# Pre-activation block: windowed local attention followed by modulated deformable 3x3 convolution

A Trainium2 kernel in Tile, and a series of changes to it. Each change is traced through the code, then its result is given.

For each image, `attention` normalises the chunks of `image`, runs the local attention on them and adds the result back. `prepare` then normalises again, writes a padded pixel table to DRAM with `to_table`, and computes sampling indices and weights in `positions`. The main loop gathers two adjacent table entries per sample on the Pool queue, weights the four corners on the Scalar and Vector engines, transposes the sums and multiplies them by `w_conv` on the Tensor engine. The generator `fronts` mixes the steps of the next image into this loop. Under `tc.manual_schedule` the four compute engines keep the traced order, and Tile adds the semaphores from its record of tile accesses and slots.

## The inputs

The reference program's inputs, by name, type and shape:

~~~text
x: float32 [8, 256, 64, 64]
L0_conv_w_qkv: float32 [768, 256]
L0_conv_w_kg: float32 [36, 192]
L0_conv_b_kg: float32 [36]
L0_conv_alpha: float32 []
L0_conv_beta: float32 []
L0_conv_w_proj: float32 [256, 256]
L1_conv_w_off: float32 [27, 256, 3, 3]
L1_conv_b_off: float32 [27]
L1_conv_w: float32 [256, 256, 3, 3]
~~~

## The kernel

This version passes the check below.

~~~python
from contextlib import ExitStack
import numpy as np
import concourse.bass as bass
import concourse.tile as tile
from concourse import mybir
from concourse._compat import with_exitstack
F32 = mybir.dt.float32
I32 = mybir.dt.int32
AF = mybir.ActivationFunctionType
ALU = mybir.AluOpType
AX = mybir.AxisListType
PSUM = bass.MemoryType.PSUM
DRAM = bass.MemoryType.DRAM
P = 128
C = 256
NT = C // P
H = W = 64
L = H * W
WP = W + 2
R = 8
N = R * W
NB = N // P
NC = H // R
KK = 9
HEADS = 4
NOM = 27
ENTRIES = (H + 2) * WP + 1
ES = 2 * C
TJ = 6
TP = R * WP // TJ
T = 8
KT = T + 2
NK = KT * KT
TC = W // T
NH = 2
GROUP = 8
EPS = 1e-5
SLOTS = NC * KK
BLOCKS = SLOTS * NB
SUM_AHEAD = 6
SCALE_AHEAD = SUM_AHEAD + 2
GATHERS = 10
LEAD = SUM_AHEAD + GATHERS
STEPS = 2 * SLOTS
STEPS_AHEAD = 12
STEPS_FIRST = 7 + 1
@with_exitstack
def preact_kernel(ctx: ExitStack, tc: tile.TileContext, a: dict, out: bass.AP):
    nc = tc.nc
    x = a["x"]
    B = x.shape[0]
    const = ctx.enter_context(tc.tile_pool(name="const", bufs=1))
    dram = ctx.enter_context(tc.tile_pool(name="dram", bufs=1, space=DRAM))
    image = const.tile([P, NT, L], F32, tag="x", name="x")
    kept = [dram.tile([P, NT, L], F32, tag=f"x1{i}", name=f"x1{i}") for i in range(2)]
    sources = x.rearrange("b (t p) l -> b p t l", p=P)
    def load_chunk(b, c, queue=nc.sync):
        s = slice(c * N, (c + 1) * N)
        queue.dma_start(image[:, :, s], sources[b][:, :, s])
    def const_tile(name, shape, queue=nc.scalar):
        t = const.tile(shape, F32, tag=name, name=name)
        queue.dma_start(t, a[name])
        return t
    for c in (0, 2, 4, 6, 7):
        load_chunk(0, c)
    gp = ctx.enter_context(tc.tile_pool(name="gp", bufs=GATHERS))
    w_qkv = [gp.tile([96, 4, C], F32, tag="g", name=f"w_qkv{i}") for i in range(2)]
    for i in range(2):
        nc.scalar.dma_start(w_qkv[i], a["w_qkv"][:, 4 * i : 4 * i + 4, :])
    w_kgT = gp.tile([96, 8, KK], F32, tag="g", name="w_kgT")
    nc.scalar.dma_start(w_kgT, a["w_kgT"])
    for c in (1, 3, 5):
        load_chunk(0, c, nc.scalar)
    alpha = const_tile("alpha", [P, 1])
    gmat = const_tile("gmat", [P, P])
    bkg = const_tile("bkg", [P, 1])
    w_qkvT = const_tile("w_qkvT", [P, NT, 3 * C])
    ident = const_tile("ident", [P, P])
    near_k = const_tile("near_k", [P, NK])
    spread = const_tile("spread", [P, NK], nc.sync)
    near = const_tile("near", [NK, T * T], nc.sync)
    turn_y = const_tile("turn_y", [P, 3, KK], nc.sync)
    turn_x = const_tile("turn_x", [P, 3, 3], nc.sync)
    beta = const_tile("beta", [P, 1], nc.sync)
    w_projT = const_tile("w_projT", [P, NT, C], nc.sync)
    w_off = const_tile("w_off", [P, NT, KK, 32], nc.sync)
    b_off = const_tile("b_off", [P, 1], nc.sync)
    base = const_tile("base", [P, NC * NB, 2 * KK], nc.sync)
    eps = const.tile([P, 1], F32, tag="eps", name="eps")
    nc.vector.memset(eps, EPS)
    one = const.tile([P, 1], F32, name="one")
    nc.vector.memset(one, 1.0)
    wts2 = []
    for i in range(2):
        t = const.tile([P, NB, HEADS, 32], F32, tag=f"wts{i}", name=f"wts{i}")
        nc.vector.memset(t, 0.0)
        wts2.append(t)
    xns = [const.tile([P, NT, R + 2, WP], F32, tag=f"xn{i}", name=f"xn{i}") for i in range(3)]
    for t in xns:
        nc.gpsimd.memset(t, 0.0)
    kt = const.tile([P, NT, R + 2, WP], F32, tag="k", name="k")
    vt = const.tile([P, NT, TC, KT, KT], F32, tag="v", name="v")
    nc.gpsimd.memset(kt, 0.0)
    nc.gpsimd.memset(vt, 0.0)
    w_effT = const.tile([P, NT, P // 2], F32, tag="w_effT", name="w_effT")
    nc.vector.memset(w_effT, 0.0)
    zero = gp.tile([P, 4 * C], F32, tag="g", name="zero")[:, :ES]
    nc.vector.memset(zero, 0.0)
    tables = []
    for i in range(min(2, B)):
        t = dram.tile([ENTRIES, ES], F32, tag=f"table{i}", name=f"table{i}")
        tables.append(t)
        nc.sync.dma_start(t[:WP], zero[:WP])
        for o in range(H * WP, ENTRIES, P):
            n = min(P, ENTRIES - o)
            nc.sync.dma_start(t[o : o + n], zero[:n])
    w_conv = const_tile("w_conv", [P, NT, KK, C], nc.sync)
    p1 = ctx.enter_context(tc.tile_pool(name="p1", bufs=1))
    p2 = ctx.enter_context(tc.tile_pool(name="p2", bufs=2))
    wp = ctx.enter_context(tc.tile_pool(name="wp", bufs=4))
    ps_a = ctx.enter_context(tc.tile_pool(name="ps_a", bufs=4, space=PSUM))
    ps_t = ctx.enter_context(tc.tile_pool(name="ps_t", bufs=2, space=PSUM))
    ps_o = ctx.enter_context(tc.tile_pool(name="ps_o", bufs=NT, space=PSUM))
    def psum_a(name):
        return ps_a.tile([P, 512], F32, tag="a", name=name)
    class Norm:
        def __init__(self, stats, name):
            self.name = name
            self.mv = mv = p1.tile([P, NT, 2], F32, tag="mv", name=f"mv_{name}")
            for ct in range(NT):
                nc.vector.bn_aggr(mv[:, ct, :], stats[:, ct].rearrange("p c s -> p (c s)"))
        def means(self):
            mv, name = self.mv, self.name
            ps = psum_a(f"gn_{name}")
            nc.tensor.matmul(ps[:, 0:NT], gmat, mv[:, :, 0], start=True, stop=True)
            self.gn = gn = p2.tile([P, 2, NT], F32, tag="gn", name=f"gn_{name}")
            nc.vector.tensor_copy(gn[:, 0, :], ps[:, 0:NT])
            self.d = d = p1.tile([P, NT], F32, tag="gnd", name=f"gnd_{name}")
            nc.vector.tensor_sub(d, mv[:, :, 0], gn[:, 0, :])
            nc.vector.tensor_mul(d, d, d)
            nc.vector.tensor_add(d, d, mv[:, :, 1])
        def ready(self):
            gn, name = self.gn, self.name
            ps = psum_a(f"gv_{name}")
            nc.tensor.matmul(ps[:, 0:NT], gmat, self.d, start=True, stop=True)
            std = p1.tile([P, NT], F32, tag="gns", name=f"gns_{name}")
            nc.scalar.activation(std, ps[:, 0:NT], AF.Sqrt, bias=eps)
            nc.vector.reciprocal(gn[:, 1, :], std)
            return gn
    def folded():
        ps = psum_a("eff")[:, : NT * HEADS * KK].rearrange(
            "p (c h k) -> p c h k", c=NT, h=HEADS
        )
        for ct in range(NT):
            for h in range(HEADS):
                for i in range(2):
                    nc.tensor.matmul(
                        ps[:, ct, h, :],
                        w_qkv[h // 2][:, 2 * (h % 2) + i, ct * P : (ct + 1) * P],
                        w_kgT[:, 2 * h + i, :],
                        start=(i == 0),
                        stop=(i == 1),
                    )
        return ps
    def fold(ps):
        for ct in range(NT):
            nc.vector.tensor_scalar(
                w_effT[:, ct, 0 : HEADS * KK],
                ps[:, ct].rearrange("p h k -> p (h k)"),
                alpha,
                None,
                ALU.mult,
            )
        nc.vector.tensor_scalar(bkg, bkg, alpha, None, ALU.mult)
    def normed(xt, gn, c, at, above=None, cts=range(NT)):
        xn = xns[at]
        lo, hi = max(0, R * c - 1), min(H, R * c + R + 1)
        if above is not None:
            kept = 2 if c + 1 < NC else 1
            lo += kept
            nc.vector.tensor_scalar(
                xn[:, :, 0:kept, 1 : W + 1],
                xns[above][:, :, R : R + kept, 1 : W + 1],
                one,
                None,
                ALU.mult,
            )
        if c == 0 and 0 in cts:
            nc.vector.memset(xn[:, :, 0, :], 0.0)
        if c == NC - 1 and 0 in cts:
            nc.vector.memset(xn[:, :, R + 1, :], 0.0)
        even = lo + (hi - lo) // 2 * 2
        for a, b in [(lo, even)] + [(even, hi)] * (even < hi):
            o = a - (R * c - 1)
            for ct in cts:
                nc.vector.tensor_scalar(
                    xn[:, ct, o : o + b - a, 1 : W + 1],
                    xt[:, ct, a * W : b * W].rearrange("p (r w) -> p r w", w=W),
                    gn[:, 0, ct : ct + 1],
                    gn[:, 1, ct : ct + 1],
                    ALU.subtract,
                    ALU.mult,
                )
        return xn
    def strided(t, step, n, offset, size):
        ap = [list(d) for d in t.ap]
        return bass.AP(
            tensor=t.tensor, offset=t.offset + offset, ap=[ap[0], [step, n], *ap[1:-1], [1, size]]
        )
    def window(t, ct, k):
        dy, dx = divmod(k, 3)
        if ct is None:
            return t[:, :, dy : dy + R, dx : dx + W]
        return t[:, ct, dy : dy + R, dx : dx + W]
    stats0: dict = {}
    norm0: dict = {}
    def first_stats(b, c):
        if c == 0:
            stats0[b] = p2.tile([P, NT, NC, 6], F32, tag="stats0", name=f"stats0_{b}")
        for ct in range(NT):
            nc.vector.bn_stats(
                stats0[b][:, ct, c, :], image[:, ct, c * N : (c + 1) * N]
            )
        if c == NC - 1:
            norm0[b] = Norm(stats0[b], f"0_{b}")
    class Attention:
        G = NB * HEADS
        def __init__(self, b, c, xn, stats):
            self.c, self.u, self.xn, self.stats = c, f"{b}_{c}", xn, stats
            self.xt, self.b = image, b
        def q(self, m):
            if m == 0:
                self.qt = p1.tile([P, NT, N], F32, tag="q", name=f"q_{self.u}")
            ps = psum_a(f"psq_{self.u}_{m}")
            for ct in range(NT):
                nc.tensor.matmul(
                    ps,
                    w_qkvT[:, ct, m * P : (m + 1) * P],
                    window(self.xn, ct, 4),
                    start=(ct == 0),
                    stop=(ct == NT - 1),
                )
            nc.scalar.copy(
                self.qt[:, m].rearrange("p (t y x) -> p y t x", y=T, x=T),
                ps.rearrange("p (y t x) -> p y t x", y=T, x=T),
            )
        def carry_k(self):
            if self.c + 1 < NC:
                nc.scalar.copy(kt[:, :, 0:2, :], kt[:, :, R : R + 2, :])
        def carry_v(self):
            if self.c + 1 < NC:
                nc.scalar.copy(
                    vt[:, :, :, 0:2, :].rearrange("p c t y x -> p (c t) (y x)"),
                    vt[:, :, :, R : R + 2, :].rearrange("p c t y x -> p (c t) (y x)"),
                )
        def keyed(self, which, m, to):
            for lo, hi in [(0, 2)] * (self.c == 0) + [(2, R + 2)]:
                ps = psum_a(f"ps{'qkv'[which]}_{self.u}_{lo}_{m}")
                o = which * C + m * P
                for ct in range(NT):
                    nc.tensor.matmul(
                        ps[:, : (hi - lo) * W],
                        w_qkvT[:, ct, o : o + P],
                        self.xn[:, ct, lo:hi, 1 : W + 1],
                        start=(ct == 0),
                        stop=(ct == NT - 1),
                    )
                to(lo, hi, ps[:, : (hi - lo) * W].rearrange("p (r w) -> p r w", w=W))
        def k(self, m):
            self.keyed(
                1, m, lambda lo, hi, ps: nc.scalar.copy(kt[:, m, lo:hi, 1 : W + 1], ps)
            )
        def v(self, m):
            def to(lo, hi, ps):
                nc.scalar.copy(
                    vt[:, m, 1 : TC - 1, lo:hi, :], strided(ps, T, TC - 2, T - 1, KT)
                )
                nc.scalar.copy(
                    strided(vt[:, m, 0, lo:hi, :], (TC - 1) * NK - 1, 2, 1, KT - 1),
                    strided(ps, W - KT + 1, 2, 0, KT - 1),
                )
            self.keyed(2, m, to)
        def products(self, jj):
            if jj == 0:
                self.qk = p1.tile([P, NB, NT, 2, NK], F32, tag="qk", name=f"qk_{self.u}")
            qk = self.qk
            self.both = both = [psum_a(f"qk_{self.u}_{jj}_{h}") for h in range(2)]
            for ct in range(NT):
                for j in range(2):
                    for t in range(2):
                        o = 2 * (2 * jj + j) + t
                        for h in range(2):
                            r = slice(64 * h, 64 * h + 64)
                            n = (2 * j + ct) * NK
                            nc.tensor.matmul(
                                both[h][64 * t : 64 * t + 64, n : n + NK],
                                self.qt[r, ct, o * T * T : (o + 1) * T * T],
                                kt[r, ct, :, T * o : T * o + KT],
                                start=True,
                                stop=True,
                            )
            o = 4 * (jj + 1) * T * T
            holds[:] = [self.qt[:, NT - 1, o - 1 : o]]
        def masked(self, jj):
            for h in range(2):
                nc.vector.tensor_mul(
                    self.qk[:, 2 * jj : 2 * jj + 2, :, h, :],
                    self.both[h][:, : 4 * NK].rearrange("p (j c k) -> p j c k", j=2, c=NT),
                    near_k.unsqueeze(1).unsqueeze(1).to_broadcast([P, 2, NT, NK]),
                )
        def logits_1(self):
            G = self.G
            qk = self.qk.rearrange("p j c h (y x) -> p (j c h y) x", x=KT)
            by = p1.tile([P, G * KT, 3], F32, tag="tw", name=f"by_{self.u}")
            nc.vector.tensor_reduce(
                by, qk[:, :, 0:9].rearrange("p g (a x) -> p g x a", x=3), AX.X, ALU.add
            )
            nc.vector.tensor_add(by[:, :, 0], by[:, :, 0], qk[:, :, 9])
            self.by = by.rearrange("p (g y) x -> p g (y x)", y=KT)
        def logits_2(self):
            G, by = self.G, self.by
            self.lt = lt = p1.tile([P, G, KK], F32, tag="lt", name=f"lt_{self.u}")
            nc.vector.tensor_reduce(
                lt, by[:, :, 0:27].rearrange("p g (a k) -> p g k a", k=KK), AX.X, ALU.add
            )
            nc.vector.tensor_add(lt[:, :, 0:3], lt[:, :, 0:3], by[:, :, 27:30])
        def generated(self):
            ps = psum_a(f"gen_{self.u}")
            for ct in range(NT):
                nc.tensor.matmul(
                    ps[64 * ct : 64 * ct + 64, :],
                    w_effT[:, ct],
                    window(self.xn, ct, 4),
                    start=True,
                    stop=True,
                )
            self.gs = gs = p1.tile([P, N], F32, tag="gs", name=f"gs_{self.u}")
            nc.scalar.activation(
                gs.rearrange("p (t y x) -> p y t x", y=T, x=T),
                ps.rearrange("p (y t x) -> p y t x", y=T, x=T),
                AF.Identity,
                bias=bkg,
            )
        def turned(self):
            ps = psum_a(f"gt_{self.u}")
            for j in range(NB):
                nc.tensor.transpose(
                    ps[:, j * P : (j + 1) * P], self.gs[:, j * P : (j + 1) * P], ident
                )
            self.gt = ps
        def summed(self):
            ps, n = self.gt, HEADS * KK
            self.kb = kb = p1.tile([P, self.G, KK], F32, tag="kb", name=f"kb_{self.u}")
            nc.vector.tensor_reduce(
                kb.rearrange("p (j h) k -> p j (h k)", j=NB),
                ps.rearrange("p (j c k) -> p j k c", j=NB, c=NT)[:, :, 0:n],
                AX.X,
                ALU.add,
            )
        def softmax_1(self):
            G, u, lt = self.G, self.u, self.lt
            mx = p1.tile([P, G], F32, tag="mx", name=f"mx_{u}")
            nc.vector.tensor_reduce(mx, lt, AX.X, ALU.max)
            nc.vector.tensor_sub(lt, lt, mx.unsqueeze(2).to_broadcast([P, G, KK]))
            nc.scalar.activation(lt, lt, AF.Exp)
        def softmax_2(self):
            G, e = self.G, self.lt
            sm = p1.tile([P, G], F32, tag="sm", name=f"sm_{self.u}")
            nc.vector.tensor_reduce(sm, e, AX.X, ALU.add)
            nc.vector.reciprocal(sm, sm)
            nc.vector.tensor_mul(e, e, sm.unsqueeze(2).to_broadcast([P, G, KK]))
        def twisted(self):
            G, kb, u = self.G, self.kb, self.u
            tw = p1.tile([P, G, 3, KK], F32, tag="tw", name=f"tw_{u}")
            nc.vector.tensor_mul(
                tw,
                kb.unsqueeze(2).to_broadcast([P, G, 3, KK]),
                turn_y.unsqueeze(1).to_broadcast([P, G, 3, KK]),
            )
            nc.vector.tensor_reduce(
                kb.rearrange("p g (a x) -> p g a x", a=3),
                tw.rearrange("p g a (y x) -> p g a x y", y=3),
                AX.X,
                ALU.add,
            )
            tw = p1.tile([P, G * 3, 3, 3], F32, tag="tw", name=f"tx_{u}")
            nc.vector.tensor_mul(
                tw,
                kb.rearrange("p g (a x) -> p (g a) x", a=3)
                .unsqueeze(2)
                .to_broadcast([P, G * 3, 3, 3]),
                turn_x.unsqueeze(1).to_broadcast([P, G * 3, 3, 3]),
            )
            nc.vector.tensor_reduce(
                kb.rearrange("p g (a c) -> p (g a) c", c=3), tw, AX.X, ALU.add
            )
        def softmax_3(self):
            nc.vector.scalar_tensor_tensor(
                wts2[self.c % 2].rearrange("p j h k -> p (j h) k")[:, :, 0:KK],
                self.lt,
                beta,
                self.kb,
                ALU.mult,
                ALU.add,
            )
        def weights(self):
            ps = psum_a(f"w_{self.u}")
            for j in range(NB):
                nc.tensor.transpose(
                    ps[:, j * P : (j + 1) * P],
                    wts2[self.c % 2][:, j].rearrange("p h k -> p (h k)"),
                    ident,
                )
            self.wsb = p1.tile([P, N], F32, tag="gs", name=f"wsb_{self.u}")
            nc.scalar.copy(self.wsb, ps)
        def spread_weights(self):
            self.wk = []
            for h in range(HEADS):
                ps = psum_a(f"wk_{self.u}_{h}")
                nc.tensor.matmul(
                    ps[:NK],
                    spread[32 * h : 32 * h + KK],
                    self.wsb[32 * h : 32 * h + KK],
                    start=True,
                    stop=True,
                )
                wk = p2.tile([NK, N], F32, tag="wk", name=f"wk_{self.u}_{h}", bufs=HEADS)
                nc.vector.tensor_mul(
                    wk.rearrange("p (t n) -> p t n", n=T * T),
                    ps[:NK].rearrange("p (t n) -> p t n", n=T * T),
                    near.unsqueeze(1).to_broadcast([NK, TC, T * T]),
                )
                self.wk.append(wk)
        def keys(self, i):
            self.vk = p1.tile([NK, TC // NH, C], F32, tag="vk", name=f"vk_{self.u}_{i}")
            for j in range(TC // NH // 2):
                ps = psum_a(f"vk_{self.u}_{i}_{j}")
                for t in range(2):
                    o = TC // NH * i + 2 * j + t
                    for ct in range(NT):
                        nc.tensor.transpose(
                            ps[:NK, t * C + ct * P : t * C + (ct + 1) * P],
                            vt[:, ct, o].rearrange("p y x -> p (y x)"),
                            ident,
                        )
                nc.scalar.copy(
                    self.vk[:, 2 * j : 2 * j + 2, :].rearrange("p t c -> p (t c)"), ps[:NK]
                )
        def weighted(self, i):
            n = N // NH
            if i == 0:
                self.acc = p1.tile([P, NT, N], F32, tag="q", name=f"acc_{self.u}")
            av = psum_a(f"av_{self.u}_{i}").rearrange("p (m n) -> p m n", m=NT)
            for g in range(2):
                for t in range(TC // NH):
                    for h in range(2):
                        o = 64 * (2 * g + h)
                        nc.tensor.matmul(
                            av[64 * h : 64 * h + 64, g, t * T * T : (t + 1) * T * T],
                            self.vk[:, t, o : o + 64],
                            self.wk[2 * g + h][:, i * n + t * T * T : i * n + (t + 1) * T * T],
                            start=True,
                            stop=True,
                        )
            nc.scalar.copy(self.acc[:, :, i * n : (i + 1) * n], av)
            holds[:] = [self.vk[:, TC // NH - 1, C - 1 : C]]
        def project(self, m):
            ps = psum_a(f"proj_{self.u}_{m}")
            for ct in range(NT):
                nc.tensor.matmul(
                    ps,
                    w_projT[:, ct, m * P : (m + 1) * P],
                    self.acc[:, ct].rearrange("p (t y x) -> p y t x", y=T, x=T),
                    start=(ct == 0),
                    stop=(ct == NT - 1),
                )
            return ps
        def add(self, m, ps):
            x1 = self.xt[:, m, self.c * N : (self.c + 1) * N]
            nc.vector.tensor_add(x1, ps, x1)
        def second_stats(self):
            for ct in range(NT):
                nc.vector.bn_stats(
                    self.stats[:, ct, self.c, :],
                    self.xt[:, ct, self.c * N : (self.c + 1) * N],
                )
            if self.b + 1 == B:
                return
            s = slice(self.c * N, (self.c + 1) * N)
            nc.sync.dma_start(kept[self.b % 2][:, :, s], self.xt[:, :, s])
    def attention(b):
        xt = image
        first, only = b == 0, b + 1 == B
        jobs, due[:] = due[:], []
        gn = norm0[b]
        gn.means()
        for job in jobs[:1]:
            job()
        stats = p2.tile([P, NT, NC, 6], F32, tag="stats", name=f"stats1_{b}")
        yield None
        gn = gn.ready()
        yield None
        xn = normed(xt, gn, 0, 2)
        for job in jobs[1:2]:
            job()
        yield None
        d = added = None
        for c in range(NC):
            if c != 1:
                a_ = Attention(b, c, xn, stats)
                a_.q(0)
                if c == 0:
                    for job in jobs[2:3]:
                        job()
                if added:
                    added.second_stats()
                if c in (2, 4, 5, 6, 7) or only and c > 2:
                    yield None
                    if c == 2:
                        for job in jobs[4:5]:
                            job()
                a_.q(1)
                yield None if c in (0, 2) else "quiet"
            else:
                a_ = follows
            ahead_of = c + 1 < NC
            at = 2 * (c % 2)
            a_.k(0)
            if ahead_of:
                xn = normed(xt, gn, c + 1, at, cts=(0,))
            yield None if ahead_of else "quiet"
            a_.k(1)
            if ahead_of:
                normed(xt, gn, c + 1, at, cts=(1,))
            yield None if ahead_of else "quiet"
            if d and not first:
                d.keys(0)
            a_.products(0)
            if c == 0:
                for job in jobs[3:4]:
                    job()
            yield None if c == 0 else "quiet"
            a_.generated()
            a_.masked(0)
            yield None
            a_.products(1)
            a_.turned()
            yield "quiet"
            if d:
                d.weighted(0)
            else:
                a_.v(0)
            a_.masked(1)
            a_.summed()
            yield None
            a_.logits_1()
            a_.carry_k()
            if d:
                d.keys(1)
                d.carry_v()
                yield None
                a_.v(0)
                a_.logits_2()
                a_.softmax_1()
                yield None
                d.weighted(1)
                a_.twisted()
            else:
                a_.v(1)
                a_.logits_2()
                yield None
                a_.softmax_1()
                a_.twisted()
                follows = Attention(b, 1, xn, stats)
                follows.q(0)
            yield None
            if d:
                a_.v(1)
            else:
                follows.q(1)
            a_.softmax_2()
            a_.softmax_3()
            yield None
            if d:
                d.add(0, d.project(0))
                yield None
            a_.weights()
            if only and c == 2:
                yield "quiet"
            if d:
                d.add(1, d.project(1))
                added = d
            yield None
            a_.spread_weights()
            if first:
                a_.keys(0)
            yield None
            d = a_
        if not first:
            d.keys(0)
        added.second_stats()
        yield None
        d.weighted(0)
        yield "quiet"
        d.keys(1)
        yield "quiet"
        d.weighted(1)
        yield "quiet"
        if not first:
            later[0]()
        yield "quiet"
        d.add(0, d.project(0))
        d.add(1, d.project(1))
        d.second_stats()
        gn = Norm(stats, f"1_{b}")
        yield None
        if not first:
            later[1]()
        yield "quiet"
        gn.means()
        yield None
        gn.ready()
        yield gn.gn
    def prepare(b, gn):
        xt = image
        table = tables[b % 2].rearrange("e (k c) -> e k c", k=2)
        def to_table(c, xn):
            for i in range(TJ // 2):
                ps = psum_a(f"ptab_{b}_{c}_{i}").rearrange("p (j e) -> p j e", j=2)
                for j in range(2):
                    o = WP + (2 * i + j) * TP
                    for ct in range(NT):
                        nc.tensor.transpose(
                            ps[:TP, j, ct * P : (ct + 1) * P],
                            xn[:, ct].rearrange("p r w -> p (r w)")[:, o : o + TP],
                            ident,
                        )
                if c % 2:
                    ts = p2.tile([TP, 2, C], F32, tag="wk", name=f"ts_{b}_{c}_{i}", bufs=HEADS)
                else:
                    if i == 0:
                        whole = p1.tile(
                            [TP, TJ // 2, 2, C], F32, tag="qk", name=f"ts_{b}_{c}"
                        )
                    ts = whole[:, i]
                nc.scalar.copy(ts, ps[:TP])
                for q in range(2):
                    e = (R * c + 1 - q) * WP + 2 * i * TP
                    nc.sync.dma_start(
                        table[e : e + 2 * TP, q, :].rearrange("(j p) e -> p j e", p=TP), ts
                    )
        class Offsets:
            def __init__(self, c, xn):
                self.c, self.xn = c, xn
            def part(self, lo, hi):
                if lo == 0:
                    self.ps = psum_a(f"om_{b}_{self.c}")
                for n in range(lo, hi):
                    k, ct = divmod(n, NT)
                    tail = n - (KK * NT - 2)
                    for half in range(1 if tail < 0 else 2):
                        g = n % 4 if tail < 0 else tail + 2 * half
                        cols, ys = slice(0, N), slice(0, R)
                        if tail >= 0:
                            cols = slice(half * N // 2, (half + 1) * N // 2)
                            ys = slice(half * R // 2, (half + 1) * R // 2)
                        nc.tensor.matmul(
                            self.ps[32 * g : 32 * g + 32, cols],
                            w_off[:, ct, k, :],
                            window(self.xn, ct, k)[:, ys],
                            start=(n < 4),
                            stop=(tail >= 0),
                        )
                if hi == KK * NT:
                    self.om = p1.tile([P, N], F32, tag="gs", name=f"om_{b}_{self.c}")
                    nc.scalar.activation(self.om, self.ps, AF.Identity, bias=b_off)
            def first(self):
                self.part(0, 8)
            def rest(self):
                self.part(8, KK * NT)
            def all(self):
                self.part(0, KK * NT)
            def turned(self, at=0):
                c = self.c
                ps = psum_a(f"omt_{b}_{c}")
                for j in range(NB):
                    nc.tensor.transpose(
                        ps[:, j * P : (j + 1) * P], self.om[:, j * P : (j + 1) * P], ident
                    )
                if at == 0:
                    turns[:] = [
                        p2.tile([P, 2 * NB, NOM], F32, tag="omt", name=f"omt_{b}_{c}", bufs=3)
                    ]
                nc.vector.tensor_reduce(
                    turns[0][:, at * NB : (at + 1) * NB],
                    ps.rearrange("p (b g o) -> p b o g", b=NB, g=4)[:, :, 0:NOM],
                    AX.X,
                    ALU.add,
                )
                return turns[0]
            def positions(self):
                positions(self.c, self.turned())
        turns: list = []
        def positions(c, omt, many=1):
            u = f"{b}_{c}"
            n = many * NB
            omt = omt[:, 0:n]
            def small(name, *shape, dt=F32):
                t = p1.tile([P, 2 * NB, *shape], dt, tag=name, name=f"{name}_{u}")
                return t[:, 0:n]
            mk = small("mk", KK)
            nc.scalar.activation(mk, omt[:, :, 18:27], AF.Sigmoid)
            pos = small("pos", 2 * KK)
            nc.vector.tensor_add(pos, omt[:, :, 0:18], base[:, c * NB : c * NB + n, :])
            nc.vector.tensor_scalar(pos, pos, -1.0, float(H), ALU.max, ALU.min)
            pi = small("pi", 2 * KK, dt=I32)
            nc.vector.tensor_copy(pi, pos)
            gt = small("gt", 2 * KK)
            nc.vector.tensor_sub(gt, pos, pi)
            fr = small("fr", KK, 2, 2).rearrange("p b k x y -> p (b k) x y")
            pos2 = pos.rearrange("p b (k d) -> p (b k) d", d=2)
            gt2 = gt.rearrange("p b (k d) -> p (b k) d", d=2)
            nc.vector.scalar_tensor_tensor(
                fr[:, :, :, 1], gt2, 0.0, gt2, ALU.is_lt, ALU.add
            )
            fl = small("fl", 2 * KK)
            fl2 = fl.rearrange("p b (k d) -> p (b k) d", d=2)
            nc.vector.tensor_sub(fl2, pos2, fr[:, :, :, 1])
            nc.vector.tensor_scalar(fr[:, :, :, 0], fr[:, :, :, 1], -1.0, 1.0, ALU.mult, ALU.add)
            nc.vector.tensor_mul(
                fr[:, :, 0, :],
                fr[:, :, 0, :],
                mk.rearrange("p b k -> p (b k)").unsqueeze(2).to_broadcast([P, n * KK, 2]),
            )
            idx = wp.tile([P, 2 * NB, KK], I32, tag="idx", name=f"idx_{u}")[:, 0:n]
            wt = wp.tile([P, 2 * NB, KK, 4], F32, tag="wt", name=f"wt_{u}")[:, 0:n]
            for m in range(many):
                found[b, c + m] = tuple(t[:, m * NB : (m + 1) * NB] for t in (idx, wt))
            nc.vector.tensor_mul(
                wt.rearrange("p b k (x y) -> p (b k) x y", y=2),
                fr[:, :, 0, :].unsqueeze(2).to_broadcast([P, n * KK, 2, 2]),
                fr[:, :, 1, :].unsqueeze(3).to_broadcast([P, n * KK, 2, 2]),
            )
            fi = small("fi", KK).rearrange("p b k -> p (b k)")
            nc.vector.tensor_scalar(
                fi, fl2[:, :, 0], float(WP * ES), float((WP + 1) * ES), ALU.mult, ALU.add
            )
            nc.vector.scalar_tensor_tensor(
                idx.rearrange("p b k -> p (b k)"),
                fl2[:, :, 1],
                float(ES),
                fi,
                ALU.mult,
                ALU.add,
            )
        xn = normed(xt, gn, 0, 0)
        yield
        if b > 0:
            later[2]()
        yield
        if b + 1 == B:
            to_table(0, xn)
            yield
            o = Offsets(0, xn)
            o.all()
            xn = normed(xt, gn, 1, 1, 0)
            yield
            for c in range(1, NC):
                to_table(c, xn)
                if c == 1:
                    o.positions()
                if c + 1 < NC:
                    xn = normed(xt, gn, c + 1, (c + 1) % 3, c % 3)
                if 1 < c < 6:
                    yield
                yield
            done = taken[b]
            for c, h in zip(range(1, NC), (1, 8, 13, 43, 48, 79, 84)):
                while done < STEPS + STEPS_AHEAD + h:
                    yield
                    done += 1
                o = Offsets(c, normed(xt, gn, c, c % 3))
                yield
                o.first()
                yield
                o.rest()
                yield
                o.positions()
                yield
                done += 4
            return
        def next_normed(c):
            xn = normed(xt, gn, c, c % 3, (c - 1) % 3)
            if c == 1:
                load_chunk(b + 1, 0)
            load_chunk(b + 1, c)
            return xn
        o, pairs = None, {}
        def turn(o):
            pairs[o.c // 2] = o.turned(o.c % 2)
        xn = {0: xn}
        def normed_at(c, part):
            for n in {
                (NC - 4, 0): [NC - 3],
                (NC - 4, 1): [NC - 2],
                (NC - 3, 0): [NC - 1],
            }.get((c, part), [c + 1] if part and c < NC - 4 else []):
                xn[n] = next_normed(n)
        for c in range(NC - 2):
            to_table(c, xn[c])
            if o:
                turn(o)
            if c == 2:
                positions(0, pairs[0], 2)
            normed_at(c, 0)
            yield
            o = Offsets(c, xn[c])
            o.all()
            if c > 0:
                first_stats(b + 1, c - 1)
            normed_at(c, 1)
            yield
        to_table(NC - 2, xn[NC - 2])
        six = Offsets(NC - 2, xn[NC - 2])
        first_stats(b + 1, NC - 3)
        yield
        to_table(NC - 1, xn[NC - 1])
        turn(o)
        first_stats(b + 1, NC - 2)
        yield
        six.part(0, 6)
        first_stats(b + 1, NC - 1)
        yield
        six.part(6, 12)
        o = Offsets(NC - 1, xn[NC - 1])
        later[:] = [o.first, o.rest, o.positions]
        due[:] = [
            lambda: six.part(12, KK * NT),
            lambda: turn(six),
            lambda: positions(2, pairs[1], 2),
            lambda: positions(4, pairs[2], 2),
            lambda: positions(6, pairs[3]),
        ]
        yield "quiet"
    found: dict = {}
    later: list = []
    due: list = []
    taken: dict = {}
    def fronts():
        for b in range(B):
            gn = None
            taken[b] = 0
            for got in attention(b):
                gn = got
                taken[b] += 1
                yield got == "quiet"
            for got in prepare(b, gn):
                taken[b] += 1
                yield got == "quiet"
    state: dict = {}
    rows: dict = {}
    sums: dict = {}
    holds: list = []
    marks = const.tile([P, 2], F32, name="marks")
    held, rest = (marks[:, i : i + 1] for i in range(2))
    pause = const.tile([P, 160], F32, name="pause")
    def gather(i):
        if i >= B * BLOCKS:
            return
        b, n = divmod(i, BLOCKS)
        c, k, j = n // NB // KK, n // NB % KK, n % NB
        g = gp.tile([P, 4 * C], F32, tag="g", name=f"g_{i}")
        nc.gpsimd.indirect_dma_start(
            out=g,
            out_offset=None,
            in_=tables[b % 2],
            in_offset=bass.IndirectOffsetOnAxis(ap=found[b, c][0][:, j, k : k + 1], axis=1),
        )
        rows[i] = g
    def scale(i):
        if i >= B * BLOCKS:
            return
        b, n = divmod(i, BLOCKS)
        c, k, j = n // NB // KK, n // NB % KK, n % NB
        s = gp.tile([P, C], F32, tag="s", name=f"s_{i}", bufs=NB + SUM_AHEAD)
        g, w = rows.pop(i), found[b, c][1][:, j, k]
        nc.scalar.activation(s, g[:, 0:C], AF.Copy, scale=w[:, 0:1])
        sums[i] = s, g, w
    def sum_corners(i):
        work = [sums[n] for n in (i, i + 1) if n in sums]
        for q in range(1, 4):
            for s, g, w in work:
                nc.vector.scalar_tensor_tensor(
                    s, g[:, q * C : (q + 1) * C], w[:, q : q + 1], s, ALU.mult, ALU.add
                )
    def ahead(i):
        scale(i + SCALE_AHEAD)
        scale(i + SCALE_AHEAD + 1)
        if state.pop("quiet", False) or i >= (B - 1) * BLOCKS:
            nc.vector.memset(rest, 0.0)
        sum_corners(i + SUM_AHEAD)
    def gathers(i):
        if holds:
            nc.gpsimd.memset(holds.pop(), 0.0)
        last = i >= (B - 1) * BLOCKS
        if last and i % NB == 0:
            nc.gpsimd.tensor_copy(held, state["v", i // NB % SLOTS][:, NT - 1, N - 1 : N])
        for n in range(2):
            gather(i + LEAD + n)
            if last:
                nc.gpsimd.memset(pause, 0.0)
    def transposes(b, n):
        c, k = divmod(n, KK)
        u = f"{b}_{c}_{k}"
        pt = [ps_t.tile([P, NB, P], F32, tag="t", name=f"pt_{u}_{ct}") for ct in range(NT)]
        for j in range(NB):
            s = sums.pop(b * BLOCKS + NB * n + j)[0]
            for ct in range(NT):
                nc.tensor.transpose(pt[ct][:, j, :], s[:, ct * P : (ct + 1) * P], ident)
        v = p2.tile([P, NT, N], F32, tag="vt", name=f"vt_{u}")
        for ct in range(NT):
            nc.scalar.copy(v[:, ct, :], pt[ct].rearrange("p b n -> p (b n)"))
        state["v", n] = v
    def product(b, n, m):
        c, k = divmod(n, KK)
        if k == KK // 2 and m == 0:
            if b + 1 < B:
                r = p1.tile([P, NT, N], F32, tag="r", name=f"r_{b}_{c}")
                nc.sync.dma_start(r, kept[b % 2][:, :, c * N : (c + 1) * N])
                state["r"] = r
        if k == 0:
            state["po"] = state.get("po", [None] * NT)[:]
            if b + 1 == B and c % 2:
                state["po"][m] = psum_a(f"po_{b}_{c}_{m}")
            else:
                state["po"][m] = ps_o.tile([P, 512], F32, tag="o", name=f"po_{b}_{c}_{m}")
        po, v = state["po"], state["v", n]
        if m == NT - 1:
            del state["v", n]
        for ct in range(NT):
            nc.tensor.matmul(
                po[m],
                w_conv[:, ct, k, m * P : (m + 1) * P],
                v[:, ct, :],
                start=(k == 0 and ct == 0),
                stop=(b + 1 < B and k == KK - 1 and ct == NT - 1),
            )
        if b + 1 == B and k == KK - 1:
            x1 = image[:, m, c * N : (c + 1) * N]
            nc.tensor.matmul(po[m], ident, x1, start=False, stop=True)
    def finished(b, c, m):
        if m == 0:
            state["y"] = p1.tile([P, NT, N], F32, tag="y", name=f"y_{b}_{c}")
        nc.scalar.copy(state["y"][:, m], state["po"][m])
    def stored(b, c, m=slice(0, NT)):
        r = state["y"][:, m]
        if b + 1 < B:
            r, y = state["r"][:, m], r
            nc.vector.tensor_add(r, y, r)
        nc.sync.dma_start(
            out[b].rearrange("(t p) l -> p t l", p=P)[:, m, c * N : (c + 1) * N], r
        )
    ordered = {
        mybir.EngineType.PE,
        mybir.EngineType.Activation,
        mybir.EngineType.DVE,
        mybir.EngineType.Pool,
    }
    with tc.manual_schedule(engines=ordered):
        ps = folded()
        for c in (0, 2, 1, 4, 3, 6, 5, 7):
            first_stats(0, c)
        fold(ps)
        steps = fronts()
        for n in range(STEPS):
            next(steps, None)
        for n in range(STEPS_FIRST - 4):
            next(steps, None)
        for i in range(GATHERS):
            gather(i)
        for i in range(0, SUM_AHEAD, 2):
            if i == 0:
                scale(0)
                scale(1)
            scale(i + 2)
            scale(i + 3)
            sum_corners(i)
            gather(i + GATHERS)
            gather(i + GATHERS + 1)
            for n in range(2 if i == 0 else 1):
                next(steps, None)
        done = STEPS + STEPS_FIRST
        last = None
        for n in range(B * SLOTS + 1):
            late, last = last, None
            if n > 0 and n % KK == 0:
                last = divmod(n // KK - 1, NC)
            for m in range(NT):
                if n < B * SLOTS:
                    if m == 0:
                        transposes(*divmod(n, SLOTS))
                    if not last:
                        ahead(NB * n + 2 * m)
                if late and m == 0:
                    stored(*late)
                if n > 0:
                    product(*divmod(n - 1, SLOTS), m)
                if last:
                    finished(*last, m)
                    ahead(NB * n + 2 * m)
                    if n == B * SLOTS:
                        stored(*last, slice(m, m + 1))
                h = NT * n + m + 1
                goal = h * STEPS + min(h, STEPS) * (STEPS_AHEAD - STEPS_FIRST)
                while (done - STEPS - STEPS_FIRST) * STEPS < goal:
                    state["quiet"] = next(steps, True)
                    done += 1
                if n < B * SLOTS:
                    gathers(NB * n + 2 * m)
def _constants():
    p = np.arange(P)
    k = np.arange(KK)
    f = np.float32
    gmat = (p[:, None] // GROUP == p[None] // GROUP).astype(f) / f(GROUP)
    key, at = np.arange(NK), np.arange(T * T)
    ky, kx = key // KT, key % KT
    dy, dx = ky[:, None] - at // T, kx[:, None] - at % T
    near = ((dy >= 0) & (dy <= 2) & (dx >= 0) & (dx <= 2)).astype(f)
    spread = np.zeros((P, NK), f)
    for g in range(HEADS):
        spread[32 * g + ky % 3 * 3 + kx % 3, key] = 1
    a, i = np.arange(3)[:, None], np.arange(3)
    turns = ((i + np.arange(3)[:, None, None] - a) % 3 == 0).astype(f)
    turn_y = np.repeat(turns[p % (T * T) // T % 3], 3, axis=2)
    turn_x = turns[p % T % 3]
    base = np.zeros((P, NC * NB, KK, 2), f)
    base[..., 0] = (2 * np.arange(NC * NB)[None, :, None] + p[:, None, None] // W) + k // 3 - 1
    base[..., 1] = (p[:, None, None] % W) + k % 3 - 1
    return {
        "gmat": gmat,
        "spread": spread,
        "near": near,
        "near_k": np.concatenate([near.T, near.T]),
        "turn_y": turn_y,
        "turn_x": turn_x,
        "base": base.reshape(P, NC * NB, 2 * KK),
        "ident": np.eye(P, dtype=f),
    }
def _laid_out(x, w_qkv, w_kg, b_kg, alpha, beta, w_proj, w_off, b_off, w):
    off = np.zeros((P, NT, KK, 32), np.float32)
    off[..., :NOM] = w_off.reshape(NOM, NT, P, KK).transpose(2, 1, 3, 0)
    boff = np.zeros((P, 1), np.float32)
    boff[:NOM, 0] = b_off
    bkg = np.zeros((P, 1), np.float32)
    bkg[: HEADS * KK, 0] = b_kg.reshape(HEADS * KK)
    return {
        "x": x.reshape(x.shape[0], C, L),
        "w_qkvT": w_qkv.reshape(3 * C, NT, P).transpose(2, 1, 0),
        "w_qkv": w_qkv.reshape(8, 96, C).transpose(1, 0, 2),
        "w_kgT": w_kg.reshape(HEADS, KK, 2, 96).transpose(3, 0, 2, 1).reshape(96, 8, KK),
        "bkg": bkg,
        "alpha": np.broadcast_to(alpha.reshape(1, 1), (P, 1)),
        "beta": np.broadcast_to(beta.reshape(1, 1), (P, 1)),
        "w_projT": w_proj.reshape(C, NT, P).transpose(2, 1, 0),
        "w_off": off,
        "b_off": boff,
        "w_conv": w.reshape(C, NT, P, KK).transpose(2, 1, 3, 0),
    }
def kernel(**inputs):
    import concourse.bacc as _bacc
    from concourse.bass_utils import run_bass_kernel_spmd as _run
    v = {n.split("_conv_")[-1]: np.asarray(t) for n, t in inputs.items()}
    arrays = {f"in_{n}_dram": np.ascontiguousarray(t) for n, t in {**_laid_out(**v), **_constants()}.items()}
    nc = _bacc.Bacc("TRN2", target_bir_lowering=False, num_devices=1)
    args = {
        n[3:-5]: nc.dram_tensor(n, t.shape, mybir.dt.from_np(t.dtype), kind="ExternalInput").ap()
        for n, t in arrays.items()
    }
    b = v["x"].shape[0]
    out = nc.dram_tensor("out_0_dram", (b, C, L), F32, kind="ExternalOutput").ap()
    with tile.TileContext(nc) as tc:
        preact_kernel(tc, args, out)
    r = _run(nc, [arrays], core_ids=[0])
    return r.results[0]["out_0_dram"].reshape(b, C, H, W)
~~~

## The check

Each version is built for the chip and then run in the instruction-level simulator with its race detector on. The run must end, and the outputs must be finite and agree with the reference within bounds. A version can fail by a data race (a PSUM bank conflict among them), a semaphore race, a deadlock, NaN or inf, wrong values, a read of memory that it has not written, or a refusal by the build. The simulator fills memory that was never written with NaN and refuses most reads of bytes that still belong to an earlier tile. Tile gives a tile its slot at its first write; tiles of one tag take their slots in the order in which the code first writes them, while other ready work may be reordered; a deadlock over slots is found when the kernel is built.

## Change 1, to the kernel above

~~~diff
--- before.py
+++ after.py
@@ -104,16 +104,20 @@
     nc.gpsimd.memset(vt, 0.0)
     w_effT = const.tile([P, NT, P // 2], F32, tag="w_effT", name="w_effT")
     nc.vector.memset(w_effT, 0.0)
-    zero = gp.tile([P, 4 * C], F32, tag="g", name="zero")[:, :ES]
+    zero = gp.tile([P, 2 * ES], F32, tag="g", name="zero")
     nc.vector.memset(zero, 0.0)
     tables = []
     for i in range(min(2, B)):
         t = dram.tile([ENTRIES, ES], F32, tag=f"table{i}", name=f"table{i}")
         tables.append(t)
-        nc.sync.dma_start(t[:WP], zero[:WP])
+        nc.sync.dma_start(t[:WP], zero[:WP, :ES])
+        nc.sync.dma_start(
+            t[WP - 1 : WP - 1 + H * WP].rearrange("(r x) e -> r (x e)", x=WP)[:, : 2 * ES],
+            zero[:H],
+        )
         for o in range(H * WP, ENTRIES, P):
             n = min(P, ENTRIES - o)
-            nc.sync.dma_start(t[o : o + n], zero[:n])
+            nc.sync.dma_start(t[o : o + n], zero[:n, :ES])
     w_conv = const_tile("w_conv", [P, NT, KK, C], nc.sync)
     p1 = ctx.enter_context(tc.tile_pool(name="p1", bufs=1))
     p2 = ctx.enter_context(tc.tile_pool(name="p2", bufs=2))
~~~

The change uses the full `zero` tile and adds one DMA per table that zeroes two adjacent entries per row, from entry `WP - 1` at a stride of `WP`. Two things are to be checked: whether the strided view stays inside `ENTRIES` and names only the padding columns, and whether its overlaps with the other zero writes and `to_table`'s writes leave every entry correct before `gather` reads it.

`WP` is 66 and `ENTRIES` is 66 · 66 + 1 = 4357. The slice runs from entry 65 up to 65 + 64 · 66 = 4289, below 4357. Split into 64 groups of 66, the first `2 * ES` = 1024 floats of group r are entries 65 + 66r and 66 + 66r: column 65 of row r and column 0 of row r + 1. The last one is entry 4224. The view stays inside the table and names only padding columns. Its source, `zero[:H]`, holds 1024 floats per partition, all set by the memset of the full tile.

Entry 65 is also zeroed by `t[:WP]`, and entry 4224 by the loop over `o`; every one of these writes stores 0. `to_table` also sends columns 0 and 65 of `xn`, which `nc.gpsimd.memset(t, 0.0)` cleared and which `normed`, writing pixels to `1 : W + 1`, leaves at 0. The new DMA writes no interior entry. The new DMA is traced on the table tile ahead of every `to_table` and `gather`, so Tile orders the later writes and reads behind it.

Verdict: it passes the check.

Result: the version passed the check.

## Change 2, on top of change 1

~~~diff
--- before.py
+++ after.py
@@ -26,8 +26,6 @@
 NOM = 27
 ENTRIES = (H + 2) * WP + 1
 ES = 2 * C
-TJ = 6
-TP = R * WP // TJ
 T = 8
 KT = T + 2
 NK = KT * KT
@@ -137,7 +135,7 @@
             mv, name = self.mv, self.name
             ps = psum_a(f"gn_{name}")
             nc.tensor.matmul(ps[:, 0:NT], gmat, mv[:, :, 0], start=True, stop=True)
-            self.gn = gn = p2.tile([P, 2, NT], F32, tag="gn", name=f"gn_{name}")
+            self.gn = gn = p2.tile([P, 3, NT], F32, tag="gn", name=f"gn_{name}")
             nc.vector.tensor_copy(gn[:, 0, :], ps[:, 0:NT])
             self.d = d = p1.tile([P, NT], F32, tag="gnd", name=f"gnd_{name}")
             nc.vector.tensor_sub(d, mv[:, :, 0], gn[:, 0, :])
@@ -150,6 +148,9 @@
             std = p1.tile([P, NT], F32, tag="gns", name=f"gns_{name}")
             nc.scalar.activation(std, ps[:, 0:NT], AF.Sqrt, bias=eps)
             nc.vector.reciprocal(gn[:, 1, :], std)
+            nc.vector.scalar_tensor_tensor(
+                gn[:, 2, :], gn[:, 0, :], -1.0, gn[:, 1, :], ALU.mult, ALU.mult
+            )
             return gn
     def folded():
         ps = psum_a("eff")[:, : NT * HEADS * KK].rearrange(
@@ -627,31 +628,50 @@
         yield gn.gn
     def prepare(b, gn):
         xt = image
-        table = tables[b % 2].rearrange("e (k c) -> e k c", k=2)
-        def to_table(c, xn):
-            for i in range(TJ // 2):
+        entries = tables[b % 2][: (H + 2) * WP].rearrange("(r x) e -> r x e", x=WP)
+        zs: dict = {}
+        def flat(c):
+            zs[c] = []
+            for ct in range(NT):
+                z = p2.tile([P, N], F32, tag="wk", name=f"z_{b}_{c}_{ct}", bufs=HEADS)
+                nc.scalar.activation(
+                    z.rearrange("p (i h w) -> p h i w", h=2, w=W),
+                    xt[:, ct, c * N : (c + 1) * N].rearrange("p (h i w) -> p h i w", h=2, w=W),
+                    AF.Identity,
+                    scale=gn[:, 1, ct : ct + 1],
+                    bias=gn[:, 2, ct : ct + 1],
+                )
+                zs[c].append(z)
+        def to_table(c):
+            z = zs.pop(c)
+            tag = ("qk", "vk", "q")[c % 3]
+            ts = p1.tile([P, R // 2, C], F32, tag=tag, name=f"ts_{b}_{c}")
+            for i in range(0, R // 2, 2):
                 ps = psum_a(f"ptab_{b}_{c}_{i}").rearrange("p (j e) -> p j e", j=2)
                 for j in range(2):
-                    o = WP + (2 * i + j) * TP
                     for ct in range(NT):
                         nc.tensor.transpose(
-                            ps[:TP, j, ct * P : (ct + 1) * P],
-                            xn[:, ct].rearrange("p r w -> p (r w)")[:, o : o + TP],
+                            ps[:, j, ct * P : (ct + 1) * P],
+                            z[ct][:, (i + j) * P : (i + j + 1) * P],
                             ident,
                         )
-                if c % 2:
-                    ts = p2.tile([TP, 2, C], F32, tag="wk", name=f"ts_{b}_{c}_{i}", bufs=HEADS)
-                else:
-                    if i == 0:
-                        whole = p1.tile(
-                            [TP, TJ // 2, 2, C], F32, tag="qk", name=f"ts_{b}_{c}"
-                        )
-                    ts = whole[:, i]
-                nc.scalar.copy(ts, ps[:TP])
-                for q in range(2):
-                    e = (R * c + 1 - q) * WP + 2 * i * TP
+                nc.scalar.copy(ts[:, i : i + 2, :], ps)
+            y = R * c
+            for h in range(2):
+                t = ts[W * h : W * h + W]
+                ap = [list(d) for d in t.ap]
+                pairs = bass.AP(
+                    tensor=t.tensor, offset=t.offset, ap=[ap[0], [C, R // 2 - 1], [1, 2 * C]]
+                )
+                o = y + 1 + R // 2 * h
+                nc.sync.dma_start(
+                    entries[o : o + R // 2 - 1, 1 : W + 1].rearrange("r x e -> x r e"), pairs
+                )
+            for r, e, i in [(y + R // 2, 0, R // 2 - 1), (y, C, 0)]:
+                for h in range(2):
                     nc.sync.dma_start(
-                        table[e : e + 2 * TP, q, :].rearrange("(j p) e -> p j e", p=TP), ts
+                        entries[r + R // 2 * h, 1 : W + 1, e : e + C],
+                        ts[W * h : W * h + W, i, :],
                     )
         class Offsets:
             def __init__(self, c, xn):
@@ -758,23 +778,25 @@
                 ALU.add,
             )
         xn = normed(xt, gn, 0, 0)
+        flat(0)
         yield
         if b > 0:
             later[2]()
         yield
         if b + 1 == B:
-            to_table(0, xn)
+            to_table(0)
+            flat(1)
             yield
             o = Offsets(0, xn)
             o.all()
-            xn = normed(xt, gn, 1, 1, 0)
+            flat(2)
             yield
             for c in range(1, NC):
-                to_table(c, xn)
+                to_table(c)
                 if c == 1:
                     o.positions()
-                if c + 1 < NC:
-                    xn = normed(xt, gn, c + 1, (c + 1) % 3, c % 3)
+                if c + 2 < NC:
+                    flat(c + 2)
                 if 1 < c < 6:
                     yield
                 yield
@@ -795,6 +817,8 @@
             return
         def next_normed(c):
             xn = normed(xt, gn, c, c % 3, (c - 1) % 3)
+            if c > NC - 4:
+                flat(c)
             if c == 1:
                 load_chunk(b + 1, 0)
             load_chunk(b + 1, c)
@@ -811,11 +835,13 @@
             }.get((c, part), [c + 1] if part and c < NC - 4 else []):
                 xn[n] = next_normed(n)
         for c in range(NC - 2):
-            to_table(c, xn[c])
+            to_table(c)
             if o:
                 turn(o)
             if c == 2:
                 positions(0, pairs[0], 2)
+            if c <= NC - 4:
+                flat(c + 1)
             normed_at(c, 0)
             yield
             o = Offsets(c, xn[c])
@@ -824,11 +850,11 @@
                 first_stats(b + 1, c - 1)
             normed_at(c, 1)
             yield
-        to_table(NC - 2, xn[NC - 2])
+        to_table(NC - 2)
         six = Offsets(NC - 2, xn[NC - 2])
         first_stats(b + 1, NC - 3)
         yield
-        to_table(NC - 1, xn[NC - 1])
+        to_table(NC - 1)
         turn(o)
         first_stats(b + 1, NC - 2)
         yield
~~~

The change builds the table from unpadded tiles `z`, normalized by `flat` on the Scalar engine, and writes only columns 1 to `W`. Two things are to be checked: whether all tiles `z` and `ts` get their `wk`, `qk`, `vk` and `q` slots without waiting on a later instruction, and whether zero, pair and single-row writes together fill both halves of every entry `gather` can read.

Tag `wk` has four slots, two pairs. `flat(0)` follows the attention's last `weighted(1)`, the final reader of its `wk` tiles. An earlier image then traces pairs for chunks 1, 2, 3, 4, 5, 5, 6, 7: chunk 5 comes from `flat(c + 1)` and again from `next_normed`. Each pair reuses the pair two before it, already read by its `to_table`; the first pair of chunk 5 has no reader. In the last image `flat(c + 2)` follows `to_table(c)`. A `ts` takes the slot of the chunk three before, or of attention tiles last read in `logits_1`, `weighted(1)` and `project`. All these reads, and any Pool memset that `holds` puts on `vk`, are traced earlier.

Partition 64h + w, plane i of `ts` is chunk row 4h + i. `pairs` fills rows y+1 to y+3 and y+5 to y+7 whole. Single rows add first halves of y+4 and y+8, and second halves of y and y+4. Eight chunks cover first halves 1 to 64 and second halves 0 to 63. The zero writes supply the remaining halves and columns 0 and 65.

Verdict: it passes the check.

Result: the version passed the check.

## Change 3, on top of change 2

~~~diff
--- before.py
+++ after.py
@@ -817,8 +817,7 @@
             return
         def next_normed(c):
             xn = normed(xt, gn, c, c % 3, (c - 1) % 3)
-            if c > NC - 4:
-                flat(c)
+            flat(c)
             if c == 1:
                 load_chunk(b + 1, 0)
             load_chunk(b + 1, c)
@@ -840,8 +839,6 @@
                 turn(o)
             if c == 2:
                 positions(0, pairs[0], 2)
-            if c <= NC - 4:
-                flat(c + 1)
             normed_at(c, 0)
             yield
             o = Offsets(c, xn[c])
~~~

The change makes `next_normed` call `flat(c)` for every chunk and removes the separate `flat(c + 1)` call from the loop in `prepare`. Two things are to be checked: whether each `flat(c)` reads its chunk of `image` before `load_chunk(b + 1, c)` overwrites it, and whether each `to_table(c)` finds its entry in `zs`, with the four `wk` slots sufficing for the tiles pending.

Inside `next_normed(c)` the order is `normed`, `flat(c)`, then `load_chunk(b + 1, c)`. Chunk 0 is read by the `flat(0)` at the head of `prepare` and reloaded only in `next_normed(1)`. `flat(c)` reads just columns `c * N : (c + 1) * N` of `image`, so no other chunk's load touches its source. Tile makes each load wait for the Scalar engine's earlier read of the same columns, so every chunk is read before it is replaced.

`normed_at` calls `next_normed` for chunks 1, 2, 3, 4 in the second halves of c = 0 to 3, for 5 and 6 at c = 4, and for 7 at c = 5 after `to_table(5)`. Each key of `zs` is thus set once, before its `to_table` pops it. With two tiles per chunk, `wk` holds two chunks. Chunk 5 takes the slots of chunk 3, read by `to_table(3)`; chunk 6 those of chunk 4, read by `to_table(4)`; chunk 7 those of chunk 5, read by `to_table(5)`. At most four tiles are pending, and every reuse follows its reads in trace order.

Verdict: it passes the check.

Result: the version passed the check.

## Change 4, to the kernel above

~~~diff
--- before.py
+++ after.py
@@ -26,8 +26,6 @@
 NOM = 27
 ENTRIES = (H + 2) * WP + 1
 ES = 2 * C
-TJ = 6
-TP = R * WP // TJ
 T = 8
 KT = T + 2
 NK = KT * KT
@@ -623,31 +621,38 @@
         yield gn.gn
     def prepare(b, gn):
         xt = image
-        table = tables[b % 2].rearrange("e (k c) -> e k c", k=2)
+        entries = tables[b % 2][: (H + 2) * WP].rearrange("(r x) e -> r x e", x=WP)
         def to_table(c, xn):
-            for i in range(TJ // 2):
+            tag = ("qk", "vk", "q")[c % 3]
+            ts = p1.tile([P, R // 2, C], F32, tag=tag, name=f"ts_{b}_{c}")
+            for i in range(0, R // 2, 2):
                 ps = psum_a(f"ptab_{b}_{c}_{i}").rearrange("p (j e) -> p j e", j=2)
                 for j in range(2):
-                    o = WP + (2 * i + j) * TP
                     for ct in range(NT):
                         nc.tensor.transpose(
-                            ps[:TP, j, ct * P : (ct + 1) * P],
-                            xn[:, ct].rearrange("p r w -> p (r w)")[:, o : o + TP],
+                            ps[:, j, ct * P : (ct + 1) * P],
+                            xn[:, ct, 1 : R + 1, 1 : W + 1].rearrange(
+                                "p (h i) w -> p i h w", h=2
+                            )[:, i + j],
                             ident,
                         )
-                if c % 2:
-                    ts = p2.tile([TP, 2, C], F32, tag="wk", name=f"ts_{b}_{c}_{i}", bufs=HEADS)
-                else:
-                    if i == 0:
-                        whole = p1.tile(
-                            [TP, TJ // 2, 2, C], F32, tag="qk", name=f"ts_{b}_{c}"
-                        )
-                    ts = whole[:, i]
-                nc.scalar.copy(ts, ps[:TP])
-                for q in range(2):
-                    e = (R * c + 1 - q) * WP + 2 * i * TP
+                nc.scalar.copy(ts[:, i : i + 2, :], ps)
+            y = R * c
+            for h in range(2):
+                t = ts[W * h : W * h + W]
+                ap = [list(d) for d in t.ap]
+                pairs = bass.AP(
+                    tensor=t.tensor, offset=t.offset, ap=[ap[0], [C, R // 2 - 1], [1, 2 * C]]
+                )
+                o = y + 1 + R // 2 * h
+                nc.sync.dma_start(
+                    entries[o : o + R // 2 - 1, 1 : W + 1].rearrange("r x e -> x r e"), pairs
+                )
+            for r, e, i in [(y + R // 2, 0, R // 2 - 1), (y, C, 0)]:
+                for h in range(2):
                     nc.sync.dma_start(
-                        table[e : e + 2 * TP, q, :].rearrange("(j p) e -> p j e", p=TP), ts
+                        entries[r + R // 2 * h, 1 : W + 1, e : e + C],
+                        ts[W * h : W * h + W, i, :],
                     )
         class Offsets:
             def __init__(self, c, xn):
~~~

The change makes `to_table` transpose only interior pixels of `xn` into one `ts` tile per chunk and write paired rows to columns 1 to `W`. Two things are to be checked: whether the overlapping `pairs` reads and the single-row writes together fill both halves of each interior entry, and whether every padding-column entry that `gather` can read has been written.

Partition 64h + w, plane i of `ts` is meant to hold chunk row 4h + i. `pairs` sends planes i and i + 1, for i = 0 to 2, to row y + 1 + 4h + i. Single rows add the first halves of y+4 and y+8 and the second halves of y and y+4. Interior entries would get both halves.

These writes name columns 1 to 64, and the zero writes cover row 0 and entries from 4224. Columns 0 and 65 of rows 1 to 63 stay unwritten, a fault that only a run can meet.

The build meets another first. A transpose computes `out = in.T @ identity` (the Trainium skill, "TensorE: Matmul & The Clock Gate"), so the data is the stationary operand, a [K, M] matrix with one free dimension. The slice of `xn` indexed `[:, i + j]` keeps h and w: two runs of 64, starting 4 · 66 elements apart, which cannot merge. `vt[:, ct, o].rearrange("p y x -> p (y x)")` does merge. The first `nc.tensor.transpose` of `to_table` is refused.

Verdict: the build refuses it.

Result: the version was refused by the build.

~~~text
AssertionError: matmul: the stationary operand (lhsT) lowers to [[1320, 128], [264, 2], [1, 64]], which must be a [K, M] pattern with exactly one free dimension (got 3 dims including the partition dim); slice or rearrange lhsT so its free dims merge (the compiler back end: "RHS AP can only have one free dimension")
  line 981, in preact_kernel: next(steps, None)
  line 862, in fronts: for got in prepare(b, gn):
  line 815, in prepare: to_table(c, xn[c])
  line 632, in to_table: nc.tensor.transpose(
~~~

## Change 5, on top of change 2

~~~diff
--- before.py
+++ after.py
@@ -102,20 +102,16 @@
     nc.gpsimd.memset(vt, 0.0)
     w_effT = const.tile([P, NT, P // 2], F32, tag="w_effT", name="w_effT")
     nc.vector.memset(w_effT, 0.0)
-    zero = gp.tile([P, 2 * ES], F32, tag="g", name="zero")
+    zero = gp.tile([P, 4 * C], F32, tag="g", name="zero")[:, :ES]
     nc.vector.memset(zero, 0.0)
     tables = []
     for i in range(min(2, B)):
         t = dram.tile([ENTRIES, ES], F32, tag=f"table{i}", name=f"table{i}")
         tables.append(t)
-        nc.sync.dma_start(t[:WP], zero[:WP, :ES])
-        nc.sync.dma_start(
-            t[WP - 1 : WP - 1 + H * WP].rearrange("(r x) e -> r (x e)", x=WP)[:, : 2 * ES],
-            zero[:H],
-        )
+        nc.sync.dma_start(t[:WP], zero[:WP])
         for o in range(H * WP, ENTRIES, P):
             n = min(P, ENTRIES - o)
-            nc.sync.dma_start(t[o : o + n], zero[:n, :ES])
+            nc.sync.dma_start(t[o : o + n], zero[:n])
     w_conv = const_tile("w_conv", [P, NT, KK, C], nc.sync)
     p1 = ctx.enter_context(tc.tile_pool(name="p1", bufs=1))
     p2 = ctx.enter_context(tc.tile_pool(name="p2", bufs=2))
~~~

The change returns `zero` to an `ES`-wide slice and removes the strided DMA over the table's side columns, keeping the zero writes of its first and last rows. Two things are to be checked: whether every entry in columns 0 and `WP - 1` that `gather` can read is still written, and whether the remaining zero writes meet `to_table`'s writes in the right order.

`to_table` writes `entries[..., 1 : W + 1]` only: columns 1 to 64. The zero writes left are `t[:WP]`, which is row 0, and the loop from `H * WP` = 4224, which is rows 64 and 65 and the last entry. Columns 0 and 65 of rows 1 to 63 have no write among these. `positions` clamps to -1 and 64, so the gathered entry has column `fl` + 1, from 0 to 65, and `gather` moves it and the next one. At w = 0 with a tap of -1, any x offset below 1 starts at column 0; at w = 63 with a tap of +1, any offset from -1 up reaches column 65.

The remaining zero writes overlap `to_table` in the second halves of row 0 and the first halves of row 64. They are traced earlier on the same tile, so Tile puts the pixels after them; this place holds.

The unwritten entries still hold the simulator's NaN fill when `gather` copies them into `g`. The run meets the NaN at that gather, before `scale` and `sum_corners` could multiply it into `s`.

Verdict: it produces NaN or inf.

Result: the version produced NaN or inf.

~~~text
NonfiniteError: table0_132 has 1024 nan elements, 0.78125% of the runs that the gather moves
~~~

## Change 6, on top of change 2

~~~diff
--- before.py
+++ after.py
@@ -148,9 +148,6 @@
             std = p1.tile([P, NT], F32, tag="gns", name=f"gns_{name}")
             nc.scalar.activation(std, ps[:, 0:NT], AF.Sqrt, bias=eps)
             nc.vector.reciprocal(gn[:, 1, :], std)
-            nc.vector.scalar_tensor_tensor(
-                gn[:, 2, :], gn[:, 0, :], -1.0, gn[:, 1, :], ALU.mult, ALU.mult
-            )
             return gn
     def folded():
         ps = psum_a("eff")[:, : NT * HEADS * KK].rearrange(
@@ -817,8 +814,7 @@
             return
         def next_normed(c):
             xn = normed(xt, gn, c, c % 3, (c - 1) % 3)
-            if c > NC - 4:
-                flat(c)
+            flat(c)
             if c == 1:
                 load_chunk(b + 1, 0)
             load_chunk(b + 1, c)
@@ -840,8 +836,6 @@
                 turn(o)
             if c == 2:
                 positions(0, pairs[0], 2)
-            if c <= NC - 4:
-                flat(c + 1)
             normed_at(c, 0)
             yield
             o = Offsets(c, xn[c])
~~~

The change removes the `scalar_tensor_tensor` on `gn[:, 2, :]` from `ready` and moves all later `flat` calls of the non-last images into `next_normed`. Two things are to be checked: whether each `flat(c)` reads its chunk of `image` before `load_chunk(b + 1, c)` replaces it, and whether every column of `gn` that `flat` reads as scale or bias has been written.

`next_normed(c)` runs `normed`, `flat(c)` and then `load_chunk(b + 1, c)`; chunk 0 is read by the `flat(0)` at the head of `prepare` and reloaded in `next_normed(1)`. Tile holds each load behind the earlier Scalar read of the same columns of `image`. Every chunk is read in time, and `normed_at` reaches chunks 1 to 7 before their `to_table`.

The tile `gn` is `[P, 3, NT]`, six floats per partition. `means` writes floats 0 and 1 with `nc.vector.tensor_copy(gn[:, 0, :], ps[:, 0:NT])`; `ready` now ends after `nc.vector.reciprocal(gn[:, 1, :], std)`, which writes floats 2 and 3. Floats 4 and 5 are left as they were. `normed` uses rows 0 and 1 only, so the whole attention of image 0 runs on sound values.

Then `prepare(0, gn)` traces `flat(0)`, whose activation takes `bias=gn[:, 2, ct : ct + 1]`, float 4 for `ct` = 0. The tile is `gn_1_0`, the second of the two-slot tag `gn`; the `gn` tile before it did not write floats 4 and 5 either. The Scalar engine therefore reads a bias that was never written.

Verdict: it reads memory that it has not written, or goes out of bounds.

Result: the version read memory that it had not written, or went out of bounds.

~~~text
RuntimeError: Attempt to read data for sbuf tensor gn_1_0_1863 (id: 190) accessed memory that's uninitialized
~~~
